# A change to a kernel

A Trainium2 kernel in raw Bass. Each change is traced through the code before it is run; then its result is given, and at the end why.

## The inputs

From the reference program:

~~~python
kernel_name = 'mk_adj_preln_d2_adj_r2_5f3689'
~~~

The reference program's inputs, by name, type and shape:

~~~text
x: float32 [4096, 128]
adj: float32 [4096, 4096]
L0_gnn_weight: float32 [128, 128]
L0_gnn_bias: float32 [128]
L1_gnn_context: float32 [4096, 256]
L1_gnn_W_common: float32 [128, 256]
L1_gnn_w_left: float32 [128]
L1_gnn_b_left: float32 []
L1_gnn_w_right: float32 [128]
L1_gnn_b_right: float32 []
~~~

## The kernel

This version passes the check below. Parts that the changes do not touch are left out, as marked.

~~~python
# ... lines 1 to 3 stand in the diff
F32 = mybir.dt.float32
F16 = mybir.dt.float16
BF16 = mybir.dt.bfloat16
I8 = mybir.dt.int8
ALU = mybir.AluOpType
ACT = mybir.ActivationFunctionType
AX_X = mybir.AxisListType.X
RMAX = bass.bass_isa.ReduceOp.max
P = 128
Q = 32
NQ = P // Q
L = 4
CH = L * P
XSLOTS = 4
# ... lines 18 to 23 stand in the diff
ARTANH_CLIP = 1.0 - 1e-7
LN_EPS = 1e-5
SLOPE = 0.2
SCALE = 4096.0
class Steps:
    def __init__(self, eng, sem, base=0):
        self.eng, self.sem, self.base, self.n = eng, sem, base, 0
    def __call__(self, ins):
        self.n += 1
        ins.then_inc(self.sem, 1)
        self.eng.wait_ge(self.sem, self.base + self.n)
def bass_two_graph_layers(nc, x, adj, weight, bias, context, w_common, w_left, b_left, w_right, b_right, out):
    N, D = x.shape
    C = context.shape[1]
    NK = N // P
    NC = N // CH
    TH = NC * HALVES
    GW = 2 * D + 2
    assert D == P and NC % 2 == 0 and NC >= 4 and w_common.shape == (P, C)
    with ExitStack() as ctx:
        def sb(name, shape, dt):
            return ctx.enter_context(nc.sbuf_tensor(name, shape, dt))
        def sem(name):
            return ctx.enter_context(nc.semaphore(name))
        mask = sb("mask", [P, NC, NK, CH], I8)
        h2_room = sb("h2_room", [P, NK * D * 4], I8)
        phase_1_bytes = NK * D * 4 + XSLOTS * CH * L * 4 + TSLOTS * CH * 4
        phase_2_bytes = 2 * NK * GW * 2 + 3 * 2 * L * CH * 2
        room = sb("room", [P, max(phase_1_bytes, phase_2_bytes) + CH * 4], I8)
        relu_u = sb("relu_u", [P, L, D], F32)
# ... lines 54 to 67 stand in the diff
            for s in shape:
                n *= s
            v = tensor[:, offset:offset + n * size].bitcast(dt)
            if len(shape) == 2:
                v = v.rearrange("p (a b) -> p a b", a=shape[0])
            if len(shape) == 3:
                v = v.rearrange("p (a b c) -> p a b c", a=shape[0], b=shape[1])
            return v
        o = 0
        xt = view(room, o, [NK, D], F32)
        o += NK * D * 4
        loaded = view(room, o, [XSLOTS, L * NQ, L * Q], F32)
        o += XSLOTS * CH * L * 4
        turned = view(room, o, [TSLOTS, CH], F32)
# ... lines 82 to 100 left out
        neg_part = view(h2_room, o, [2, GW], F32)
        o += 2 * GW * 4
        y = view(h2_room, o, [L, D], F32)
        o += L * D * 4
        x1k = view(h2_room, o, [L, D], F32)
        nl = [nl_even, nl_odd]
        scratch = mask[:, :, :, :].rearrange("p c k i -> p (c k i)")
        place = [NK * CH]
        for n, slots in enumerate((pos, neg, pos, neg)):
            slots.append(view(scratch, n * L * CH * 2, [L, CH], BF16))
        def tmp(shape):
            n = 4
            for d in shape:
                n *= d
# ... lines 115 to 138 stand in the diff
        zeroed, ident_made, powers_made = sem("ident_zeroed"), sem("ident_made"), sem("powers_made")
        adj_in = [sem(f"adj_loaded_{s}") for s in range(XSLOTS)]
        block_turned, block_multiplied, half_signed = sem("block_turned"), sem("block_multiplied"), sem("half_signed")
        dve_step, pool_step, weight_heads, weights_summed = (sem("dve_step"), sem("pool_step"), sem("weight_heads"),
# ... lines 143 to 149 stand in the diff
        mx_done, mx_squared, mx_copied = sem("mx_done"), sem("mx_squared"), sem("mx_copied")
        roots_asked, roots_done = sem("roots_asked"), sem("roots_done")
# ... lines 152 to 162 stand in the diff
        shrunk_ready, tanh_ready = sem("shrunk_ready"), sem("tanh_ready")
        xk_loaded, x1_ready, x1_stored = sem("xk_loaded"), sem("x1_ready"), sem("x1_stored")
        var_ready, std_ready, norm2_ready, h2_ready = (sem("var_ready"), sem("std_ready"), sem("norm2_ready"),
# ... lines 166 to 179 left out
        x_l, cx_l = (t.rearrange("(s b l q) d -> l b q s d", b=NQ, l=L, q=Q) for t in (x, context))
# ... lines 181 to 201 left out
        def by_l(t, l, j=None):
            v = t.rearrange("p (s l) d -> p l s d", l=L)[:, l]
            return v if j is None else v[:, j * L:(j + 1) * L]
# ... lines 205 to 207 left out
        groups = [(u // 2, u % 2, [L * s + u // 2 for s in range(L * (u % 2), L * (u % 2) + L)])
                  for u in range(NK // L)]
        NG = len(groups)
        assert NK // L // 2 == L
# ... lines 212 to 221 stand in the diff
                for b in range(NQ):
                    sp.dma_start(os[b], xk[b * Q:(b + 1) * Q]).then_inc(x1_stored, 16)
            def load_x(p):
                if not (isinstance(p, int) and p == 0):
                    sp.wait_ge(x1_stored, p * (16 * NQ))
                    sp.wait_ge(h2_ready, p)
                xs = pick(x_n, p)
                for b in range(NQ):
                    sp.dma_start(xk[b * Q:(b + 1) * Q], xs[b]).then_inc(xk_loaded, 16)
            def load(c, _):
                rows = pick(adj_n, c)
                for g in range(NC):
                    if not (isinstance(c, int) and c == 0 and g < XSLOTS):
                        sp.wait_ge(block_turned, c * NK + L * (g - XSLOTS + 1))
# ... lines 236 to 241 stand in the diff
                        load_x(c - 1)
            chunked(sp, load)
            store_x1(NC - 2)
            load_x(NC - 1)
            def neg_left_row(c, parity):
                sp.dma_start(nl[parity], (nl_dram[c * L:(c + 1) * L] if isinstance(c, int) else
                                          nl_dram[bass.ds(c * L, L)]).rearrange("(a l) p -> a (l p)", a=1)
                             .broadcast_to([P, CH])).then_inc(nl_loaded[parity], 16)
            def rows_out(p):
                os = pick(out_n, p)
                for b in range(NQ):
                    sp.dma_start(x1k[b * Q:(b + 1) * Q], os[b]).then_inc(x1_loaded, 16)
# ... lines 254 to 266 left out
            sp.wait_ge(x1_stored, NC * 16 * NQ)
# ... lines 268 to 273 left out
            rows_out(NC - 2)
            rows_out(NC - 1)
# ... lines 276 to 281 stand in the diff
            pool.wait_ge(zeroed, 1)
            nc.gpsimd.affine_select(out=ident[:], in_=ident[:], compare_op=ALU.not_equal, fill=1.0, base=0,
                                    pattern=[[-1, P]], channel_multiplier=1).then_inc(ident_made, 1)
            pool.dma_start(Wc, w_common).then_inc(context_weights_in, 16)
            for n, w in enumerate((w_left, w_right)):
                pool.dma_start(wlr[:, n:n + 1], w.rearrange("(d a) -> d a", a=1)).then_inc(context_weights_in, 16)
            for n, w in enumerate((b_left, b_right)):
                pool.dma_start(wlr[:, 2 + n:3 + n], w.broadcast_to([P, 1])).then_inc(context_weights_in, 16)
            pool.wait_ge(powers_made, 1)
            inv_root, root = (powers[:, n:n + 1] for n in (0, L))
            def power(dst, src, exponent):
                n = src.shape[1]
                return nc.gpsimd.tensor_tensor(dst, src, exponent.broadcast_to([P, n]), ALU.pow)
            pool.wait_ge(bias_summed, 1)
            power(post[:, 1:2], post[:, 0:1], root)
            power(post[:, 3:4], post[:, 0:1], inv_root).then_inc(bias_powers, 1)
# ... lines 298 to 324 stand in the diff
            pool.wait_ge(weight_cols, 1)
            for g in range(NC):
                ks, place_of = (slice(n * L, n * L + L) for n in (g, (g - 1) % NC))
                scaled, head, rest = h2[:, place_of, :], G[0][:, ks, 0:D], G[0][:, ks, D:2 * D]
# ... lines 329 to 339 left out
            def last_steps(c, parity):
# ... lines 341 to 348 left out
                pool.wait_ge(x1_loaded, c * (16 * NQ) + 16 * NQ)
                nc.gpsimd.tensor_tensor(y, y, x1k, ALU.add).then_inc(y_ready, 1)
            chunked(pool, last_steps)
        @block.tensor
        def _(pe):
            pe.wait_ge(ident_made, 1)
            pe.wait_ge(weights_in, 16 * 3)
            pe.transpose(ps_W[:, 0:P], W_in, ident[:]).then_inc(small_turned, 1)
# ... lines 357 to 367 stand in the diff
                    pe.wait_ge(h_ready, L * (u + 1))
                    if u >= 2:
                        pe.wait_ge(hT_copied, u - 1)
                    for n, k in enumerate(groups[u][2]):
                        mm = pe.transpose(ps_hT[u % 2][:, n * P:(n + 1) * P], h[:, k, :], ident[:])
                    mm.then_inc(hT_turned, 1)
                if u >= 1:
                    t = u - 1
                    pe.wait_ge(hT_copied, t + 1)
                    if t >= 2:
# ... lines 378 to 405 stand in the diff
                    pe.wait_ge(relu_ready, p)
                    pe.wait_ge(u_squared, p)
                for l in range(L):
                    mm = pe.transpose(support[:, l, :], support_T[:, l * P:(l + 1) * P], ident[:])
                mm.then_inc(support_turned, 1)
            def product(c, parity):
                number = isinstance(c, int)
                if not number or c >= 2:
                    pe.wait_ge(support_copied, c - 1)
                for k in range(NK):
                    pe.wait_ge(block_turned, c * NK + k + 1)
                    if number and c == 0:
                        pe.wait_ge(xt_ready, k + 1)
                    pe.matmul(acc[parity], xt[:, k, :], turned[:, k % TSLOTS, :],
# ... lines 420 to 428 stand in the diff
                number = isinstance(c, int)
                for g in range(NC):
                    pe.wait_ge(parts_ready, c * NC + g + 1)
                    for t in range(L):
# ... lines 433 to 439 left out
                        for kk in range(L):
# ... lines 441 to 444 left out
                            for w, part in ((0, neg), (1, pos)):
                                mm = pe.matmul(ps[:, 2 * t + w, 0:GW], part[slot(c, g)][:, kk, t * P:(t + 1) * P],
                                               G[w][:, k, :], start=(k == 0), stop=(k == NK - 1))
                        if g == NC - 1:
                            mm.then_inc(rows_summed, 1)
                        elif t == L - 1:
                            mm.then_inc(parts_used, 1)
            chunked(pe, attend)
        @block.scalar
        def _(act):
# ... lines 455 to 464 stand in the diff
                    act.wait_ge(mx_done, u - 1)
                nc.scalar.activation(hT[:, u % 2, :], ps_hT[u % 2], ACT.Copy).then_inc(hT_copied, 1)
# ... lines 467 to 475 stand in the diff
                    nc.scalar.activation(h[:, k, :], x_in[:, k, :], ACT.Relu, bias=sv[:, 3, k:k + 1],
                                         scale=sv[:, 2, k:k + 1]).then_inc(h_ready, 1)
                if u >= 1:
                    copy_hT(u - 1)
                if u >= 2:
                    copy_mx(u - 2)
# ... lines 482 to 508 stand in the diff
                    act.wait_ge(block_multiplied, p * NK + NK)
                    if not (isinstance(p, int) and p == 0):
                        act.wait_ge(support_turned, p)
                    nc.scalar.activation(support_T[:], acc_of[0], ACT.Copy).then_inc(support_copied, 1)
                def squares():
                    act.wait_ge(relu_ready, p + 1)
                    nc.scalar.activation(sq1, support, ACT.Square).then_inc(u_squared, 1)
                    nc.scalar.activation(sq2, relu_u[:], ACT.Square).then_inc(relu_squared, 1)
                def tanh():
                    act.wait_ge(shrunk_ready, p + 1)
                    nc.scalar.activation(post[:, 28:32], post[:, 24:28], ACT.Tanh).then_inc(tanh_ready, 1)
                def normed():
                    act.wait_ge(norm2_ready, p + 1)
                    if isinstance(p, int) and p == NC - 1:
                        act.wait_ge(rest0_ready, 1)
                    for l in range(L):
                        dst = (h2[:, row + l, :] if isinstance(p, int) else
                               h2[:, bass.ds(row + l, 1), :].rearrange("p o d -> p (o d)"))
                        ins = nc.scalar.activation(dst, xk[:, l, :], ACT.Relu, bias=post[:, 36 + l:37 + l],
                                                   scale=post[:, 48 + l:49 + l])
                    ins.then_inc(h2_ready, 1)
                return {0: copy, 4: squares, 8: tanh, 13: normed}
            acc_of = [None]
            def signs(c, parity):
                number = isinstance(c, int)
# ... lines 534 to 549 stand in the diff
            acc_of[0] = acc[1]
            last = post_steps(NC - 1)
            last[0]()
            last[4]()
            def edges(c, parity):
                number = isinstance(c, int)
                mc = mask[:, c] if number else mask[:, bass.ds(c, 1)].rearrange("p o k i -> p (o k) i")
                for g in range(NC):
                    if number and c == 0:
                        act.wait_ge(h2_ready, g + 1)
                        for k in range(g * L, g * L + L):
                            nc.scalar.activation(G[1][:, k, 0:D], h2[:, k, :], ACT.Copy,
                                                 scale=s1_col[:, k:k + 1]).then_inc(head_ready, 1)
# ... lines 563 to 572 left out
                    nc.scalar.activation(neg[slot(c, g)], mc[:, g * L:(g + 1) * L, :], ACT.Relu,
                                         scale=4.0).then_inc(edges_ready, 1)
# ... lines 575 to 590 left out
            def scale_rows(p):
                for t in range(L):
# ... lines 593 to 595 left out
                    nc.scalar.activation(neg_part[:, t % 2, :], ps[:, 2 * t, 0:GW], ACT.Copy,
                                         scale=cols(b_col, p * L + t, 1)).then_inc(neg_scaled, 1)
# ... lines 598 to 601 left out
        def _(dve):
            v = nc.vector
            step = Steps(dve, dve_step)
            def affine0(l):
                dve.wait_ge(rstd0_ready, l + 1)
                v.scalar_tensor_tensor(out=cols_l(sv[:, 3, :], l), in0=by_l(mv0, l)[:, :, 0], scalar=-1.0,
                                       in1=cols_l(sv[:, 2, :], l), op0=ALU.mult, op1=ALU.mult).then_inc(
                    affine_ready, 1)
            for l in range(L):
                dve.wait_ge(x_in_sem[l], 16 * NQ)
                ks = range(l, NK, L)
# ... lines 613 to 617 left out
                for k in ks:
                    ins = v.bn_aggr(mv0[:, k, :], stats0[:, k, :])
# ... lines 620 to 641 stand in the diff
                    dve.wait_ge(h_squared, u + 1)
                    v.reduce_sum(cols_l(sv[:, 5, :], l, j), by_l(x_in, l, j), AX_X)
                if u >= 2:
                    l, j, ks = groups[u - 2]
# ... lines 646 to 654 stand in the diff
                step(v.tensor_scalar(p, n, cap, None, ALU.min))
                v.tensor_scalar(lo, p, 1.0, None, ALU.add)
                v.tensor_scalar(hi, p, -1.0, 1.0, ALU.mult, ALU.add).then_inc(act_asked, 1)
# ... lines 658 to 663 left out
                dve.wait_ge(act_done, asked)
                step(v.tensor_tensor(lo, lo, hi, ALU.subtract))
                step(v.scalar_tensor_tensor(out=s, in0=lo, scalar=-0.5, in1=s, op0=ALU.mult, op1=ALU.add))
                step(v.tensor_tensor(s, s, m, ALU.mult))
# ... lines 668 to 674 stand in the diff
            step(v.tensor_scalar(P1, sv[:, 11, :], MAX_NORM, None, ALU.min))
            step(v.tensor_tensor(X2, P1, P1, ALU.mult))
            step(v.tensor_tensor(P1, P1, sv[:, 25, :], ALU.mult))
            XY = sv[:, 16, :]
# ... lines 679 to 691 left out
            step(v.tensor_tensor(T2, A, B, ALU.mult))
            step(v.tensor_tensor(T2, T2, MB, ALU.mult))
            step(v.scalar_tensor_tensor(out=T1, in0=T2, scalar=2.0, in1=T1, op0=ALU.mult, op1=ALU.add))
# ... lines 695 to 739 stand in the diff
                chain = Steps(dve, dve_step, p * POST + step.n)
                UI, RN, INV, F, VN, TH_, TF, CO = (post[:, a:b] for a, b in (
                    (8, 12), (12, 16), (16, 20), (20, 24), (24, 28), (28, 32), (32, 36), (56, 60)))
                def relu():
                    dve.wait_ge(support_turned, p + 1)
                    v.tensor_scalar(relu_u[:], support, 0.0, None, ALU.max).then_inc(relu_ready, 1)
                def sums():
                    dve.wait_ge(u_squared, p + 1)
                    v.reduce_sum(post[:, 0:4], sq1, AX_X)
                    dve.wait_ge(relu_squared, p + 1)
                    chain(v.reduce_sum(post[:, 4:8], sq2, AX_X))
                    v.tensor_scalar(post[:, 0:8], post[:, 0:8], MIN_NORM2, None, ALU.max).then_inc(sums_ready, 1)
                def shrink():
                    dve.wait_ge(norms_ready, p + 1)
                    chain(v.tensor_scalar(F, UI, ARTANH_RIM, 1.0, ALU.mult, ALU.min))
                    v.tensor_tensor(VN, F, RN, ALU.mult).then_inc(shrunk_ready, 1)
                def residual():
                    dve.wait_ge(tanh_ready, p + 1)
                    v.reciprocal(INV, VN)
                    chain(v.scalar_tensor_tensor(out=TF, in0=TH_, scalar=MAX_NORM, in1=F, op0=ALU.min, op1=ALU.mult))
                    chain(v.tensor_tensor(CO, TF, INV, ALU.mult))
                    dve.wait_ge(xk_loaded, p * (16 * NQ) + 16 * NQ)
                    for l in range(L):
                        ins = v.scalar_tensor_tensor(out=xk[:, l, :], in0=relu_u[:, l, :], scalar=CO[:, l:l + 1],
                                                     in1=xk[:, l, :], op0=ALU.mult, op1=ALU.add)
                    ins.then_inc(x1_ready, 1)
                def spread():
                    dve.wait_ge(x1_ready, p + 1)
                    for l in range(L):
                        ins = v.bn_stats(stats[:, l, :], xk[:, l, :])
                    chain(ins)
                    v.memset(post[:, 61:62], 0.0)
                    for l in range(L):
                        ins = v.bn_aggr(mv[:, l, :], stats[:, l, :])
                    chain(ins)
                    v.tensor_scalar(post[:, 40:44], mv[:, :, 1], LN_EPS, None, ALU.add).then_inc(var_ready, 1)
                def affine():
                    dve.wait_ge(std_ready, p + 1)
                    if not first:
                        dve.wait_ge(h2_ready, p)
                    v.scalar_tensor_tensor(out=post[:, 36:40], in0=mv[:, :, 0], scalar=-1.0, in1=post[:, 48:52],
                                           op0=ALU.mult, op1=ALU.mult).then_inc(norm2_ready, 1)
                    chain_len[0] = chain.n
                return {6: relu, 10: sums, 14: shrink, 18: residual, 21: spread, 25: affine}
# ... lines 784 to 802 stand in the diff
            last = [f for _, f in sorted(post_steps(NC - 1).items())]
# ... lines 804 to 809 stand in the diff
            dve.wait_ge(weight_heads, 1)
            for w, s_col in ((0, s0_col), (1, s1_col)):
                ins = v.tensor_tensor(G[w][:, :, 2 * D + 1], s_col[:], G[w][:, :, 2 * D], ALU.subtract)
# ... lines 813 to 820 left out
            def split(c, parity):
                number = isinstance(c, int)
# ... lines 823 to 865 left out
def kernel(**inputs):
# ... lines 867 to 871 left out
    arrays, args = {}, []
    for name in _INS:
# ... lines 874 to 877 left out
        args.append(nc.dram_tensor(f"in_{name}_dram", a.shape, _mybir.dt.from_np(a.dtype), kind="ExternalInput").ap())
    for i, (shape, dtype) in enumerate(_OUTS):
        dt = _mybir.dt.from_np(_np.dtype(dtype))
        args.append(nc.dram_tensor(f"out_{i}_dram", shape, dt, kind="ExternalOutput").ap())
# ... lines 882 to 884 left out
~~~

## The check

Each version is built for the chip and then run in the instruction-level simulator with its race detector on. The run must end, and the outputs must be finite and agree with the reference within bounds. A version can fail by a data race, a semaphore race, a deadlock, NaN or inf, wrong values, a read of memory that it has not written, or a refusal by the build. The simulator fills memory that was never written with NaN and refuses most reads of bytes that still belong to an earlier tile. The race detector takes semaphore waits and drains, with what follows from them, as order. Queue order serves between TensorE's matmuls and transposes, except in the row-tile case below; on another engine it does not order a compute instruction's write after an earlier compute instruction's read, whatever the distance. It also counts as data races, when nothing orders them, two engines on one PSUM bank and 32-partition quadrant, reads included; two matmuls from different row tiles of one tiling mode into one bank and quadrant; and two Pool instructions in which different Q7 cores both read or both write the same 16 partitions, the cores being counted from each operand's start partition. A wait on an engine's compute instruction covers its earlier compute instructions. Most reads of SBUF or PSUM bytes last written under another tensor's name are refused, padding included.

## Change 1, to the kernel above

~~~diff
--- before.py
+++ after.py
@@ -1,3 +1,4 @@
+import math
 from contextlib import ExitStack
 import concourse.bass as bass
 from concourse import mybir
@@ -18,6 +19,8 @@
 HB = 2
 HALVES = L // HB
 TSLOTS = 4
+XT_AHEAD = 4
+BESIDE = 8
 MIN_NORM2 = 1e-30
 MAX_NORM = 1.0 - 1e-5
 ARTANH_RIM = 6.103033822758835
@@ -54,14 +57,14 @@
         xk = sb("xk", [P, L, D], F32)
         ident = sb("ident", [P, P], F32)
         r_col = sb("r_col", [P, NK], F32)
-        a_col = sb("a_col", [P, NK], F32)
-        b_col = sb("b_col", [P, NK], F32)
-        s1_col = sb("s1_col", [P, NK], F32)
-        s0_col = sb("s0_col", [P, NK], F32)
+        factors = sb("factors", [P, 4, NK], F32)
+        a_col, b_col, s1_col, s0_col = (factors[:, n, :] for n in range(4))
         post = sb("post", [P, 64], F32)
         stats = sb("stats", [P, L, 6], F32)
         mv = sb("mv", [P, L, 2], F32)
         powers = sb("powers", [P, 2 * L], F32)
+        euler = sb("euler", [P, 1], F32)
+        constants = sb("constants", [P, 3], F32)
         def view(tensor, offset, shape, dt):
             size = {F32: 4, F16: 2, BF16: 2}[dt]
             n = 1
@@ -115,24 +118,21 @@
             place[0] += n
             assert place[0] <= NC * NK * CH
             return view(scratch, place[0] - n, shape, F32)
-        x_in, h, mx, cx = tmp([NK, D]), tmp([NK, D]), tmp([NK, D]), tmp([NK, C])
-        W_in, WT, WTb, b_colv, hb_colv = tmp([D]), tmp([D]), tmp([1]), tmp([1]), tmp([1])
+        cx, v_rows, w_wide, lr, extreme = tmp([NK, C]), tmp([2, C]), tmp([2, P]), tmp([2, NK]), tmp([NK])
+        neg_l, wlr, Wc = tmp([NK]), tmp([4]), tmp([C])
+        x_in, h, mx = tmp([NK, D]), tmp([NK, D]), tmp([NK, D + 1])
+        W_in, WT, b_colv, hb_colv = tmp([D]), tmp([D + 1]), tmp([1]), tmp([1])
         bias_b, hb, b_sq = tmp([D]), tmp([D]), tmp([D])
-        Wc, wlr, vc = tmp([C]), tmp([4]), tmp([2, 2])
-        hT, cxT, fb = tmp([2, L * P]), tmp([2, L * P]), tmp([2, D])
+        hT, fb = tmp([2, L * P]), tmp([XT_AHEAD, D])
         stats0, mv0 = tmp([NK, 6]), tmp([NK, 2])
-        sv = tmp([26, NK])
-        nlT, l_col = tmp([P]), tmp([NK])
+        sv, table_cells = tmp([26, NK]), tmp([5])
+        products = x_in.rearrange("p k d -> p (k d)")[:, 0:BESIDE * C].rearrange("p (k c) -> p k c", c=C)
         ps = ctx.enter_context(nc.psum_tensor("ps", [P, 8, 512], F32))
         acc = [ps[:, 0, :], ps[:, 1, :]]
         support, sq1, sq2 = (ps[:, n, :].rearrange("p (l d) -> p l d", l=L) for n in (5, 6, 7))
         ps_hT = [ps[:, 0, :], ps[:, 1, :]]
-        ps_mx = [ps[:, n, :].rearrange("p (l d) -> p l d", l=L) for n in (2, 3)]
-        ps_mb = ps[:, 4, 0:NK]
-        ps_W, ps_v = ps[:, 5, 0:P + 1], ps[:, 5, P + 4:P + 8]
-        ps_lr = ps[:, 5, 256:256 + 2 * NK]
-        ps_cxT = [ps[:, 6, :], ps[:, 7, :]]
-        ps_nl = ps[:, 4, 128:128 + P]
+        ps_mx = [ps[:, n:n + 2, 0:2 * (D + 1)].rearrange("p n (a d) -> p n a d", a=2) for n in (2, 6)]
+        ps_v, ps_W = ps[:, 4, :], ps[:, 5, 0:P + 1]
         nl_dram = nc.dram_tensor("neg_left", (NK, P), F32, kind="Internal").ap()
         weights_in, context_weights_in = sem("weights_in"), sem("context_weights_in")
         x_in_sem, cx_in = [sem(f"x_loaded_{l}") for l in range(L)], [sem(f"context_loaded_{l}") for l in range(L)]
@@ -143,7 +143,7 @@
                                                             sem("weights_summed"))
         bias_summed, bias_powers, bias_tanh, bias_ready = (sem("bias_summed"), sem("bias_powers"), sem("bias_tanh"),
                                                            sem("bias_ready"))
-        small_turned, wt_copied, wtb_made = sem("small_turned"), sem("wt_copied"), sem("wtb_made")
+        small_turned, wt_copied, w_widened = sem("small_turned"), sem("wt_copied"), sem("w_widened")
         var0_ready, rstd0_ready, affine_ready, h_ready = (sem("var0_ready"), sem("rstd0_ready"), sem("affine_ready"),
                                                           sem("h_ready"))
         hT_turned, hT_copied, h_squared = sem("hT_turned"), sem("hT_copied"), sem("h_squared")
@@ -152,11 +152,8 @@
         act_asked, act_done = sem("act_asked"), sem("act_done")
         tangent_scales, fb_ready, xt_ready = sem("tangent_scales"), sem("fb_ready"), sem("xt_ready")
         v_made, v_copied = sem("v_made"), sem("v_copied")
-        cx_turned, cx_copied, lr_made = sem("context_turned"), sem("context_copied"), sem("lr_made")
-        rmax_part, rmax_all = sem("rmax_part"), sem("rmax_all")
-        nl_ready, nl_turned, nl_copied, nl_stored = (sem("nl_ready"), sem("nl_turned"), sem("nl_copied"),
-                                                     sem("nl_stored"))
-        expo_asked, expo_done = sem("expo_asked"), sem("expo_done")
+        beside_step, rmax_all, nl_stored, factors_ready = (sem("beside_step"), sem("rmax_all"), sem("nl_stored"),
+                                                           sem("factors_ready"))
         support_copied, support_turned = sem("support_copied"), sem("support_turned")
         relu_ready, u_squared, relu_squared = sem("relu_ready"), sem("u_squared"), sem("relu_squared")
         sums_ready, norms_ready = sem("sums_ready"), sem("norms_ready")
@@ -212,10 +209,11 @@
         block = ctx.enter_context(nc.Block())
         @block.sync
         def _(sp):
-            for t, src, into in ((x_in, x_l, x_in_sem), (cx, cx_l, cx_in)):
+            def load_nodes(t, src, into):
                 for l in range(L):
                     for b in range(NQ):
                         sp.dma_start(by_l(t, l)[b * Q:(b + 1) * Q], src[l, b]).then_inc(into[l], 16)
+            load_nodes(x_in, x_l, x_in_sem)
             def store_x1(p):
                 sp.wait_ge(x1_ready, p + 1)
                 os = pick(out_n, p)
@@ -236,6 +234,8 @@
                     for b in range(NQ):
                         sp.dma_start(loaded[b * Q:(b + 1) * Q, g % XSLOTS], rows[g, b]).then_inc(
                             adj_in[g % XSLOTS], 16)
+                    if isinstance(c, int) and c == 0 and g == XSLOTS - 1:
+                        load_nodes(cx, cx_l, cx_in)
                     if g == 1 and not (isinstance(c, int) and c < 2):
                         store_x1(c - 2)
                     if g == 3 and not (isinstance(c, int) and c < 1):
@@ -276,6 +276,9 @@
             sp.wait_ge(out_stored, NC * 16 * NQ)
         @block.gpsimd
         def _(pool):
+            nc.gpsimd.memset(euler[:], math.e)
+            for n, value in enumerate((SLOPE, SCALE, 0.0)):
+                nc.gpsimd.memset(constants[:, n:n + 1], value)
             nc.gpsimd.memset(powers[:, 0:L], -0.5)
             nc.gpsimd.memset(powers[:, L:2 * L], 0.5).then_inc(powers_made, 1)
             nc.gpsimd.memset(ident[:], 0.0).then_inc(zeroed, 1)
@@ -298,27 +301,85 @@
             for l in range(L):
                 pool.wait_ge(var0_ready, l + 1)
                 power(cols_l(sv[:, 2, :], l), cols_l(sv[:, 0, :], l), inv_root).then_inc(rstd0_ready, 1)
-            for u, (l, j, ks) in enumerate(groups):
-                pool.wait_ge(h_ready, L * (u + 1))
-                nc.gpsimd.tensor_tensor(by_l(x_in, l, j), by_l(h, l, j), by_l(h, l, j), ALU.mult).then_inc(h_squared, 1)
-            for n, rows in enumerate((2, 1)):
-                pool.wait_ge(roots_asked, n + 1)
-                ss = sv[:, 5:5 + rows, :].rearrange("p a k -> p (a k)")
-                inv = sv[:, 24:24 + rows, :].rearrange("p a k -> p (a k)")
-                power(inv, ss, inv_root).then_inc(roots_done, 1)
-                pool.wait_ge(roots_done, 2 * n + 1)
-                power(ss, ss, root).then_inc(roots_done, 1)
-            pool.wait_ge(rmax_part, 1)
-            nc.gpsimd.partition_all_reduce(post[:, 63:64], post[:, 62:63], P, RMAX).then_inc(rmax_all, 1)
-            pool.wait_ge(nl_copied, 1)
-            pool.dma_start(nl_dram, nlT[0:NK, :]).then_inc(nl_stored, 16)
+            pool.wait_ge(context_weights_in, 16 * 5)
+            nc.gpsimd.tensor_copy(w_wide, wlr[:, 0:2].unsqueeze(2).broadcast_to([P, 2, P])).then_inc(w_widened, 1)
+            for u in range(NG + 2):
+                if u < NG:
+                    l, j, ks = groups[u]
+                    pool.wait_ge(h_ready, L * (u + 1))
+                    nc.gpsimd.tensor_tensor(by_l(x_in, l, j), by_l(h, l, j), by_l(h, l, j), ALU.mult).then_inc(
+                        h_squared, 1)
+                if u >= 2:
+                    l, j, ks = groups[u - 2]
+                    pool.wait_ge(mx_copied, u - 1)
+                    pool.wait_ge(h_squared, u - 1)
+                    got = by_l(mx, l, j)[:, :, 0:D]
+                    nc.gpsimd.tensor_tensor(by_l(h, l, j), got, got, ALU.mult).then_inc(mx_squared, 1)
+            side = Steps(pool, beside_step)
+            def left_or_right(w, part):
+                ks = slice(part * BESIDE, (part + 1) * BESIDE)
+                if w == 0 and part == 0:
+                    pool.wait_ge(v_copied, 1)
+                    pool.wait_ge(roots_asked, 1)
+                    for l in range(L):
+                        pool.wait_ge(cx_in[l], 16 * NQ)
+                side(nc.gpsimd.tensor_tensor(products, cx[:, ks, :],
+                                             v_rows[:, w, :].unsqueeze(1).broadcast_to([P, BESIDE, C]), ALU.mult))
+                n = C // 2
+                while n:
+                    dst = products[:, :, 0:n] if n > 1 else lr[:, w, ks].unsqueeze(2)
+                    side(nc.gpsimd.tensor_tensor(dst, products[:, :, 0:n], products[:, :, n:2 * n], ALU.add))
+                    n //= 2
+            def exponents():
+                tt = nc.gpsimd.tensor_tensor
+                side(tt(r_col[:], lr[:, 1, :], wlr[:, 3:4].broadcast_to([P, NK]), ALU.add))
+                side(tt(lr[:, 0, :], lr[:, 0, :], wlr[:, 2:3].broadcast_to([P, NK]), ALU.add))
+                side(tt(neg_l, constants[:, 2:3].broadcast_to([P, NK]), lr[:, 0, :], ALU.subtract))
+                pool.dma_start(nl_dram.rearrange("k p -> p k"), neg_l, allow_slow_non_contiguous=True).then_inc(
+                    nl_stored, 16)
+                for k in range(1, NK):
+                    so_far = r_col[:, 0:1] if k == 1 else extreme[:, k % 2:k % 2 + 1]
+                    side(nc.gpsimd.tensor_scalar(extreme[:, 1 - k % 2:2 - k % 2], r_col[:, k:k + 1], so_far, None,
+                                                 ALU.max))
+                nc.gpsimd.partition_all_reduce(extreme[:, 2:3], extreme[:, NK % 2:NK % 2 + 1], P, RMAX).then_inc(rmax_all, 1)
+                pool.wait_ge(rmax_all, 1)
+                R = extreme[:, 2:3].broadcast_to([P, NK])
+                side(tt(a_col, lr[:, 0, :], R, ALU.add))
+                side(tt(s1_col, r_col[:], R, ALU.subtract))
+                side(tt(b_col, a_col, constants[:, 0:1].broadcast_to([P, NK]), ALU.mult))
+                side(tt(s0_col, s1_col, constants[:, 0:1].broadcast_to([P, NK]), ALU.mult))
+                nc.gpsimd.tensor_scalar(lr[:, 0, :], a_col, 0.0, None, ALU.max)
+                side(nc.gpsimd.tensor_scalar(extreme, a_col, 0.0, SLOPE, ALU.min, ALU.mult))
+                side(tt(lr[:, 0, :], lr[:, 0, :], extreme, ALU.add))
+                side(tt(a_col, a_col, lr[:, 0, :], ALU.subtract))
+                side(tt(b_col, b_col, lr[:, 0, :], ALU.subtract))
+            def exponentials(n):
+                two = factors[:, 2 * n:2 * n + 2, :].rearrange("p a k -> p (a k)")
+                side(nc.gpsimd.tensor_tensor(two, euler[:].broadcast_to([P, 2 * NK]), two, ALU.pow))
+                if n == 1:
+                    nc.gpsimd.tensor_tensor(two, two, constants[:, 1:2].broadcast_to([P, 2 * NK]), ALU.mult).then_inc(
+                        factors_ready, 1)
+                    pool.wait_ge(nl_stored, 16)
+            parts = [(left_or_right, (w, part)) for w in range(2) for part in range(NK // BESIDE)]
+            parts += [(exponents, ()), (exponentials, (0,)), (exponentials, (1,))]
+            def beside(n=1):
+                for _ in range(n):
+                    if parts:
+                        f, args = parts.pop(0)
+                        f(*args)
+            beside(4)
             def norms(p):
                 pool.wait_ge(sums_ready, p + 1)
                 nc.gpsimd.tensor_tensor(post[:, 8:16], post[:, 0:8], powers[:], ALU.pow).then_inc(norms_ready, 1)
             def inverse_std(p):
                 pool.wait_ge(var_ready, p + 1)
                 nc.gpsimd.tensor_tensor(post[:, 48:52], post[:, 40:44], powers[:, 0:L], ALU.pow).then_inc(std_ready, 1)
-            with pool.Fori(0, NC - 1) as p:
+            for p in range(4):
+                norms(p)
+                beside()
+                inverse_std(p)
+                beside()
+            with pool.Fori(4, NC - 1) as p:
                 norms(p)
                 inverse_std(p)
             norms(NC - 1)
@@ -357,11 +418,9 @@
             pe.wait_ge(bias_ready, 1)
             pe.matmul(ps_W[:, P:P + 1], W_in, hb_colv, start=True, stop=True).then_inc(small_turned, 1)
             pe.wait_ge(wt_copied, 1)
-            pe.wait_ge(wtb_made, 1)
-            pe.wait_ge(context_weights_in, 16 * 5)
-            for hf in range(2):
-                mm = pe.matmul(ps_v[:, 2 * hf:2 * hf + 2], Wc[:, hf * P:(hf + 1) * P], wlr[:, 0:2], start=True,
-                               stop=True)
+            pe.wait_ge(w_widened, 1)
+            for w in range(2):
+                mm = pe.matmul(ps_v[:, w * C:(w + 1) * C], w_wide[:, w, :], Wc, start=True, stop=True)
             mm.then_inc(v_made, 1)
             for u in range(NG + 1):
                 if u < NG:
@@ -378,28 +437,8 @@
                         pe.wait_ge(mx_copied, t - 1)
                     for n, k in enumerate(groups[t][2]):
                         lhs = hT[:, t % 2, n * P:(n + 1) * P]
-                        pe.matmul(ps_mx[t % 2][:, n, :], lhs, WT, start=True, stop=True)
-                        mm = pe.matmul(ps_mb[:, k:k + 1], lhs, WTb, start=True, stop=True)
+                        mm = pe.matmul(ps_mx[t % 2][:, n // 2, n % 2, :], lhs, WT, start=True, stop=True)
                     mm.then_inc(mx_done, 1)
-            pe.wait_ge(v_copied, 1)
-            for l in range(L):
-                pe.wait_ge(cx_in[l], 16 * NQ)
-            for u in range(NK // 2 + 1):
-                if u < NK // 2:
-                    if u >= 2:
-                        pe.wait_ge(cx_copied, u - 1)
-                    for n in range(4):
-                        mm = pe.transpose(ps_cxT[u % 2][:, n * P:(n + 1) * P],
-                                          cx[:, 2 * u + n // 2, (n % 2) * P:(n % 2 + 1) * P], ident[:])
-                    mm.then_inc(cx_turned, 1)
-                if u >= 1:
-                    t = u - 1
-                    pe.wait_ge(cx_copied, t + 1)
-                    for n in range(4):
-                        k = 2 * t + n // 2
-                        mm = pe.matmul(ps_lr[:, 2 * k:2 * k + 2], cxT[:, t % 2, n * P:(n + 1) * P],
-                                       vc[:, n % 2, :], start=(n % 2 == 0), stop=(n % 2 == 1))
-            mm.then_inc(lr_made, 1)
             def turn_support(p):
                 pe.wait_ge(support_copied, p + 1)
                 if not (isinstance(p, int) and p == 0):
@@ -420,9 +459,6 @@
                               start=(k == 0), stop=(k == NK - 1)).then_inc(block_multiplied, 1)
                     if k == 4 and not (number and c == 0):
                         turn_support(c - 1)
-                    if k == 8 and number and c == 0:
-                        pe.wait_ge(nl_ready, 1)
-                        pe.transpose(ps_nl[0:NK, :], sv[:, 23, :], ident[:]).then_inc(nl_turned, 1)
             chunked(pe, product)
             turn_support(NC - 1)
             def attend(c, parity):
@@ -455,10 +491,10 @@
             act.dma_start(W_in, weight).then_inc(weights_in, 16)
             act.dma_start(b_colv, bias.rearrange("(d a) -> d a", a=1)).then_inc(weights_in, 16)
             act.dma_start(bias_b, bias.rearrange("(a d) -> a d", a=1).broadcast_to([P, D])).then_inc(weights_in, 16)
-            act.wait_ge(small_turned, 1)
-            nc.scalar.activation(WT, ps_W[:, 0:P], ACT.Copy).then_inc(wt_copied, 1)
             act.wait_ge(bias_powers, 1)
             nc.scalar.activation(post[:, 2:3], post[:, 1:2], ACT.Tanh).then_inc(bias_tanh, 1)
+            act.wait_ge(small_turned, 2)
+            nc.scalar.activation(WT, ps_W, ACT.Copy).then_inc(wt_copied, 1)
             def copy_hT(u):
                 act.wait_ge(hT_turned, u + 1)
                 if u >= 2:
@@ -467,9 +503,8 @@
             def copy_mx(u):
                 l, j, ks = groups[u]
                 act.wait_ge(mx_done, u + 1)
-                act.wait_ge(h_squared, u + 1)
-                nc.scalar.activation(by_l(h, l, j), ps_mx[u % 2], ACT.Square).then_inc(mx_squared, 1)
-                nc.scalar.activation(by_l(mx, l, j), ps_mx[u % 2], ACT.Copy).then_inc(mx_copied, 1)
+                nc.scalar.activation(by_l(mx, l, j).rearrange("p (n a) d -> p n a d", a=2), ps_mx[u % 2],
+                                     ACT.Copy).then_inc(mx_copied, 1)
             for u, (l, j, ks) in enumerate(groups):
                 act.wait_ge(affine_ready, l + 1)
                 for k in ks:
@@ -482,27 +517,24 @@
             copy_hT(NG - 1)
             copy_mx(NG - 2)
             copy_mx(NG - 1)
-            def copy_cx(u):
-                act.wait_ge(cx_turned, u + 1)
-                nc.scalar.activation(cxT[:, u % 2, :], ps_cxT[u % 2], ACT.Copy).then_inc(cx_copied, 1)
             act.wait_ge(v_made, 1)
-            nc.scalar.activation(vc.rearrange("p a b -> p (a b)"), ps_v, ACT.Copy).then_inc(v_copied, 1)
-            todo = list(range(NK // 2))
-            def some_cx(n):
-                for _ in range(n):
-                    copy_cx(todo.pop(0))
-            some_cx(4)
-            for n, (fn, row, rows) in enumerate(((ACT.Ln, 8, 2), (ACT.Tanh, 11, 1), (ACT.Ln, 8, 2))):
-                act.wait_ge(act_asked, n + 1)
-                nc.scalar.activation(sv[:, row:row + rows, :], sv[:, row:row + rows, :], fn).then_inc(act_done, 1)
-                if n < 2:
-                    some_cx(2 if n == 0 else 8)
-            some_cx(len(todo))
+            nc.scalar.activation(v_rows.rearrange("p a b -> p (a b)"), ps_v, ACT.Copy).then_inc(v_copied, 1)
+            act.wait_ge(powers_made, 1)
+            for n, (asked, count, fn, row, rows, done) in enumerate((
+                    (roots_asked, 1, ACT.Sqrt, 5, 2, roots_done), (act_asked, 1, ACT.Ln, 8, 2, act_done),
+                    (act_asked, 2, ACT.Tanh, 11, 1, act_done), (roots_asked, 2, ACT.Sqrt, 5, 1, roots_done),
+                    (act_asked, 3, ACT.Ln, 8, 2, act_done))):
+                nc.scalar.activation(table_cells[:, n:n + 1], powers[:, L:L + 1], fn)
+                act.wait_ge(asked, count)
+                nc.scalar.activation(sv[:, row:row + rows, :], sv[:, row:row + rows, :], fn).then_inc(done, 1)
+            def bias_part(k):
+                if k >= XT_AHEAD:
+                    act.wait_ge(xt_ready, k - XT_AHEAD + 1)
+                nc.scalar.activation(fb[:, k % XT_AHEAD, :], hb, ACT.Copy, scale=sv[:, 14, k:k + 1]).then_inc(
+                    fb_ready, 1)
             act.wait_ge(tangent_scales, 1)
-            for k in range(NK):
-                if k >= 2:
-                    act.wait_ge(xt_ready, k - 1)
-                nc.scalar.activation(fb[:, k % 2, :], hb, ACT.Copy, scale=sv[:, 14, k:k + 1]).then_inc(fb_ready, 1)
+            for k in range(XT_AHEAD):
+                bias_part(k)
             def post_steps(p):
                 row = p * L
                 def copy():
@@ -534,16 +566,14 @@
                 acc_of[0] = acc[1 - parity]
                 steps = {} if number and c == 0 else post_steps(c - 1)
                 mc = mask[:, c] if number else mask[:, bass.ds(c, 1)].rearrange("p o k i -> p (o k) i")
-                if number and c == 1:
-                    act.wait_ge(nl_stored, 16)
                 for half in range(TH):
                     act.wait_ge(block_turned, c * NK + HB * (half + 1))
                     slots = half % HALVES * HB
                     nc.scalar.activation(mc[:, half * HB:(half + 1) * HB, :], turned[:, slots:slots + HB, :],
                                          ACT.Sign).then_inc(half_signed, 1)
-                    if number and c == 0 and half == 8:
-                        act.wait_ge(expo_asked, 1)
-                        nc.scalar.activation(sv[:, 16:20, :], sv[:, 16:20, :], ACT.Exp).then_inc(expo_done, 1)
+                    if number and c == 0:
+                        for k in range(XT_AHEAD + half * HB, min(NK, XT_AHEAD + (half + 1) * HB)):
+                            bias_part(k)
                     if half in steps:
                         steps[half]()
             chunked(act, signs)
@@ -620,22 +650,33 @@
                 step(ins)
                 v.tensor_scalar(cols_l(sv[:, 0, :], l), by_l(mv0, l)[:, :, 1], LN_EPS, None, ALU.add).then_inc(
                     var0_ready, 1)
+                if l == 1:
+                    dve.wait_ge(bias_tanh, 1)
+                    step(v.scalar_tensor_tensor(out=post[:, 4:5], in0=post[:, 2:3], scalar=MAX_NORM,
+                                                in1=post[:, 3:4], op0=ALU.min, op1=ALU.mult))
+                    v.tensor_scalar(hb_colv, b_colv, post[:, 4:5], None, ALU.mult).then_inc(bias_ready, 1)
                 if l == 0:
                     dve.wait_ge(weights_in, 16 * 3)
                     step(v.tensor_tensor(b_sq, bias_b, bias_b, ALU.mult))
                     step(v.reduce_sum(post[:, 0:1], b_sq, AX_X))
                     v.tensor_scalar(post[:, 0:1], post[:, 0:1], MIN_NORM2, None, ALU.max).then_inc(bias_summed, 1)
             affine0(L - 1)
-            dve.wait_ge(bias_tanh, 1)
-            step(v.scalar_tensor_tensor(out=post[:, 4:5], in0=post[:, 2:3], scalar=MAX_NORM, in1=post[:, 3:4],
-                                        op0=ALU.min, op1=ALU.mult))
-            v.tensor_scalar(hb_colv, b_colv, post[:, 4:5], None, ALU.mult).then_inc(bias_ready, 1)
             step(v.tensor_scalar(hb, bias_b, post[:, 4:5], None, ALU.mult))
             step(v.tensor_tensor(b_sq, hb, hb, ALU.mult))
             step(v.reduce_sum(post[:, 5:6], b_sq, AX_X))
             b2 = post[:, 5:6]
-            dve.wait_ge(small_turned, 2)
-            v.tensor_copy(WTb, ps_W[:, P:P + 1]).then_inc(wtb_made, 1)
+            def turn_block(c, k):
+                g, l = k // L, k % L
+                if l == 0:
+                    dve.wait_ge(adj_in[g % XSLOTS], c * (16 * NQ * NC // XSLOTS) + 16 * NQ * (g // XSLOTS + 1))
+                if not (isinstance(c, int) and c == 0 and k < TSLOTS):
+                    dve.wait_ge(block_multiplied, c * NK + k - TSLOTS + 1)
+                    if k % HB == 0:
+                        dve.wait_ge(half_signed, c * TH + (k - TSLOTS) // HB + 1)
+                v.transpose(
+                    turned[:, k % TSLOTS, :].rearrange("p (l b i) -> p b l i", l=L, b=NQ),
+                    loaded[:, g % XSLOTS, :, l * Q:(l + 1) * Q].rearrange("p (b l) q -> p b l q", b=NQ)).then_inc(
+                    block_turned, 1)
             for u in range(NG + 2):
                 if u < NG:
                     l, j, ks = groups[u]
@@ -646,9 +687,8 @@
                     dve.wait_ge(mx_squared, u - 1)
                     ins = v.reduce_sum(cols_l(sv[:, 6, :], l, j), by_l(h, l, j), AX_X)
             step(ins)
-            dve.wait_ge(mx_done, NG)
-            step(v.tensor_copy(sv[:, 7, :], ps_mb))
-            HN, MN, MB, P1, X2, T1, T2 = (sv[:, n, :] for n in (5, 6, 7, 10, 12, 13, 14))
+            HN, MN, P1, X2, T1, T2 = (sv[:, n, :] for n in (5, 6, 10, 12, 13, 14))
+            MB = mx[:, :, D]
             def artanh_over(n, inv, dst, cap, asked):
                 lo, hi = sv[:, 8, :], sv[:, 9, :]
                 p, q, s, m = sv[:, 15, :], sv[:, 20, :], sv[:, 21, :], sv[:, 22, :]
@@ -668,7 +708,10 @@
                 step(v.scalar_tensor_tensor(out=lo, in0=lo, scalar=0.5, in1=s, op0=ALU.mult, op1=ALU.add))
                 step(v.tensor_tensor(dst, lo, inv, ALU.mult))
             v.tensor_scalar(sv[:, 5:7, :], sv[:, 5:7, :], MIN_NORM2, None, ALU.max).then_inc(roots_asked, 1)
-            dve.wait_ge(roots_done, 2)
+            for k in range(TSLOTS):
+                turn_block(0, k)
+            dve.wait_ge(roots_done, 1)
+            step(v.reciprocal(sv[:, 24:26, :], sv[:, 5:7, :]))
             artanh_over(HN, sv[:, 24, :], T1, ARTANH_CLIP, 1)
             v.tensor_tensor(sv[:, 11, :], T1, MN, ALU.mult).then_inc(act_asked, 1)
             dve.wait_ge(act_done, 2)
@@ -695,45 +738,16 @@
             step(v.tensor_tensor(T2, B, B, ALU.mult))
             step(v.scalar_tensor_tensor(out=HN, in0=T2, scalar=b2, in1=T1, op0=ALU.mult, op1=ALU.add))
             v.tensor_scalar(HN, HN, MIN_NORM2, None, ALU.max).then_inc(roots_asked, 1)
-            dve.wait_ge(roots_done, 4)
+            dve.wait_ge(roots_done, 2)
+            step(v.reciprocal(sv[:, 24, :], HN))
             artanh_over(HN, sv[:, 24, :], T1, MAX_NORM, 3)
             v.tensor_tensor(T2, B, T1, ALU.mult)
             v.tensor_tensor(T1, A, T1, ALU.mult).then_inc(tangent_scales, 1)
             dve.wait_ge(tangent_scales, 1)
-            for k in range(NK):
+            def tangent(k):
                 dve.wait_ge(fb_ready, k + 1)
-                if k == 0:
-                    dve.wait_ge(mx_copied, NC)
-                v.scalar_tensor_tensor(out=xt[:, k, :], in0=mx[:, k, :], scalar=T1[:, k:k + 1], in1=fb[:, k % 2, :],
-                                       op0=ALU.mult, op1=ALU.add).then_inc(xt_ready, 1)
-            E1, E0, EA, EB = (sv[:, n, :] for n in (16, 17, 18, 19))
-            R = post[:, 63:64]
-            def left_right():
-                lr = ps_lr.rearrange("p (k w) -> p w k", w=2)
-                dve.wait_ge(lr_made, 1)
-                dve.wait_ge(context_weights_in, 16 * 5)
-                v.tensor_scalar(r_col[:], lr[:, 1], wlr[:, 3:4], None, ALU.add)
-                step(v.tensor_scalar(l_col, lr[:, 0], wlr[:, 2:3], None, ALU.add))
-                v.tensor_scalar(sv[:, 23, :], l_col, -1.0, None, ALU.mult).then_inc(nl_ready, 1)
-                v.reduce_max(post[:, 62:63], r_col[:], AX_X).then_inc(rmax_part, 1)
-            def exponents():
-                dve.wait_ge(nl_turned, 1)
-                v.tensor_copy(nlT[0:NK, :], ps_nl[0:NK, :]).then_inc(nl_copied, 1)
-                dve.wait_ge(rmax_all, 1)
-                v.tensor_scalar(EA, l_col, R, None, ALU.add)
-                step(v.tensor_scalar(E1, r_col[:], R, None, ALU.subtract))
-                v.tensor_scalar(E0, E1, SLOPE, None, ALU.mult)
-                step(v.tensor_scalar(EB, EA, SLOPE, None, ALU.mult))
-                step(v.tensor_tensor(sv[:, 13, :], EA, EB, ALU.max))
-                v.tensor_tensor(EA, EA, sv[:, 13, :], ALU.subtract)
-                v.tensor_tensor(EB, EB, sv[:, 13, :], ALU.subtract).then_inc(expo_asked, 1)
-            def weights():
-                dve.wait_ge(expo_done, 1)
-                v.tensor_copy(a_col[:], EA)
-                v.tensor_copy(b_col[:], EB)
-                v.tensor_scalar(s1_col[:], E1, SCALE, None, ALU.mult)
-                step(v.tensor_scalar(s0_col[:], E0, SCALE, None, ALU.mult))
-            at_chunk_0 = {4: left_right, 12: exponents, 24: weights}
+                v.scalar_tensor_tensor(out=xt[:, k, :], in0=mx[:, k, 0:D], scalar=T1[:, k:k + 1],
+                                       in1=fb[:, k % XT_AHEAD, :], op0=ALU.mult, op1=ALU.add).then_inc(xt_ready, 1)
             POST = 6
             def post_steps(p):
                 first = isinstance(p, int) and p == 0
@@ -784,19 +798,12 @@
             chain_len = [0]
             def turn(c, parity):
                 number = isinstance(c, int)
-                steps = at_chunk_0 if number and c == 0 else post_steps(c - 1)
+                steps = {} if number and c == 0 else post_steps(c - 1)
                 for k in range(NK):
-                    g, l = k // L, k % L
-                    if l == 0:
-                        dve.wait_ge(adj_in[g % XSLOTS], c * (16 * NQ * NC // XSLOTS) + 16 * NQ * (g // XSLOTS + 1))
                     if not (number and c == 0 and k < TSLOTS):
-                        dve.wait_ge(block_multiplied, c * NK + k - TSLOTS + 1)
-                        if k % HB == 0:
-                            dve.wait_ge(half_signed, c * TH + (k - TSLOTS) // HB + 1)
-                    v.transpose(
-                        turned[:, k % TSLOTS, :].rearrange("p (l b i) -> p b l i", l=L, b=NQ),
-                        loaded[:, g % XSLOTS, :, l * Q:(l + 1) * Q].rearrange("p (b l) q -> p b l q", b=NQ)).then_inc(
-                        block_turned, 1)
+                        turn_block(c, k)
+                    if number and c == 0:
+                        tangent(k)
                     if k in steps:
                         steps[k]()
             chunked(dve, turn)
@@ -804,6 +811,7 @@
             last.pop(0)()
             last.pop(0)()
             dve.wait_ge(block_multiplied, NC * NK)
+            dve.wait_ge(factors_ready, 1)
             for w, s_col in ((0, s0_col), (1, s1_col)):
                 ins = v.tensor_copy(G[w][:, :, 2 * D], s_col[:])
             ins.then_inc(weight_heads, 1)
~~~

### Trace

1. Hunks in diff order.
 - Header: adds `math`, `XT_AHEAD = 4`, `BESIDE = 8`.
 - SBUF: `a_col`..`s0_col` become views of `factors`; `euler` and `constants` are new.
 - Scratch: the `tmp` list is reordered with `cx` first. `mx` and `WT` grow to D+1 columns, `fb` gets 4 slots, and `products` overlays `x_in`. `ps_mx` moves to banks 2,3 and 6,7, `ps_v` to bank 4.
 - Semaphores: the context-turn, `lr`, `nl_turned` and `expo` groups go; `w_widened`, `beside_step` and `factors_ready` arrive.
 - Sync: the `cx` loads move after adjacency slot 3 of chunk 0.
 - Pool: takes over the squares of `mx`, both context products, the exponents and the exponentials, partly between `norms(p)` and `inverse_std(p)` for p = 0..3.
 - PE: one 129-column matmul per k, wide `ps_v` matmuls, no context transposes.
 - ACT: copies `ps_W` whole, square roots on ACT, `bias_part`, and the wait on `nl_stored` at c == 1 is gone.
 - DVE: the bias part moves to l == 1, `turn_block` and `tangent` run interleaved, `at_chunk_0` is gone, and a `factors_ready` wait is added.

2. Sizes. `assert NK // L // 2 == L` gives NK = 32, hence N = 4096 and NC = 8. The removed context loop cuts each k into two halves of P, so C = 256. `scratch` is the whole mask, 8 × 32 × 512 = 131072 bytes per partition, and `place` starts at NK * CH = 16384 and rises. In order: `cx` 32768 bytes, to 49152; `v_rows` 2048, to 51200; `w_wide` 1024, to 52224; `lr`, `extreme`, `neg_l`, `wlr` and `Wc` end at 53776. `x_in`, `h` and `mx` (16512) end at 103056. The rest is 512+516+4+4, 1536, 4096, 2048, 768+256, 3328 and 20, ending at 116144. The assert holds.

3. PSUM. Does a D+1 output cross a bank? Each bank holds two groups of 129 columns, 258 of 512. `ps_v` is 2 × 256 = 512 columns, exactly bank 4, and each matmul covers 256. The second `start=True` in bank 4 clears bits, not data, as the Trainium skill's PSUM page states. The same holds for `ps_W`'s last column beside its transpose. No partial sum is open in either case.

4. Start-up order. ACT waits `small_turned` 2 before WT. That needs `bias_ready`, which DVE gives at l == 1 after `bias_tanh`; ACT issues this before its wait. `bias_tanh` needs `bias_powers`, which Pool gives after `bias_summed` at DVE's l == 0. No cycle appears. `v_made` needs `w_widened`, which Pool gives after the `context_weights_in` and `var0_ready` waits, neither of which depends on PE.

5. Squares. Pool writes `by_l(h, l, j)` after `mx_copied` u-1. That follows `mx_done`, `hT_copied` and the PE transposes that read h. DVE reads it after `mx_squared`. `MB = mx[:, :, D]` is written by ACT's copy, and DVE reaches it through `mx_squared`, which followed `mx_copied`. `products` overwrites `x_in` only after `roots_asked` 1, which follows both DVE sums. These close.

6. Interleave at chunk 0. Could `bias_part` and `tangent` lock? First trips: ACT makes fb 0..3; DVE does tangent(0..3), with blocks 0..3 turned earlier. ACT half 0 signs and then makes k = 4, 5 after `xt_ready` 1 and 2. DVE at k = 4 waits `block_multiplied` 1 and `half_signed` 1, then `fb_ready` 5. Middle, half 6: k = 16, 17 need `xt_ready` 13 and 14, while `block_turned` 14 needs, of the tangents, only earlier ones. Last, half 14 and 15: the range is capped by NK, empty from half 14. No cycle. The `cx` loads come after adjacency g = 3, before any waited load, so they are issued too.

7. Pool's part list. `parts` has 4 entries for w = 0, 4 for w = 1, then exponents and two exponentials, 11 in all. `beside(4)` takes w = 0. Then p = 0 takes (1,0) and (1,1), p = 1 takes (1,2) and (1,3), p = 2 takes exponents and exponentials(0), p = 3 takes exponentials(1). The Fori from 4 to 6 and the last call keep the norms count. Counts agree.

8. When does that work run against the mask writes? `signs(c)` writes `mc = mask[:, c]`, bytes c*16384 up to (c+1)*16384. Chunk 1 writes 16384..32767, which in the new order is `cx` k = 0..15. In the old order that region was `x_in`. Half 0 of chunk 1 writes k = 0, 1 of the mask, bytes 16384..17407, exactly `cx[:, 0, :]`.
 Pool part (1,0) reads `cx[:, 0:8, :]`, bytes 16384..24575. It comes after `norms(0)`, whose `pool.wait_ge(sums_ready, 1)` is met only by DVE's `sums` at k = 10 of chunk 1.

9. Is there an order for that pair? ACT half 0 of chunk 1 waits only `block_turned` 32 + 2 = 34. DVE reaches 34 after k = 1 of chunk 1, before `sums` at k = 10. DVE's Pool waits up to there are `rstd0_ready`, `h_squared` and `mx_squared`, all before part (0,0). The removed `act.wait_ge(nl_stored, 16)` would have tied signs(1) to Pool's store; no printed ACT line replaces it. `norms_ready` is first waited at DVE k = 14, later than half 0. So nothing orders the ACT write before or after Pool's read.

10. Could the read still win? `sums_ready` at k = 10 needs `u_squared`, from ACT's `squares` at half 4 of chunk 1, which ACT issues after half 0's write. Pool's read therefore always starts after that write is issued, yet half 0's own `half_signed` is waited by DVE at k = 4, so that write may be ordered ahead of the read, with `cx` already overwritten. That corrects step 9 for half 0: ordered, but wrong data. For later halves: half 8 writes mask k = 16, 17, bytes 24576..25599, `cx[:, 8, :]`, which part (1,1) reads. Part (1,0) covers mask k = 0..15, halves 0..7. Halves 5..7 sit after `squares`, and Pool's read waits only on `sums_ready`, which DVE posts after `block_turned` 43; half 5 needs 44. Half 5 writes bytes 21504..22527, `cx[:, 5, :]`, unordered with Pool's read of part (1,0).

11. Other overlaps of the same kind: chunk 2 signs cover `cx` k = 16..31 against parts (1,2) and (1,3) at p = 1; chunk 3 covers `v_rows`, `lr`, `extreme` and `products`. The w = 0 parts have no wait tying them to signs(1) half 0 either.

12. Forecast: both overwritten context data and an unordered pair are present. The wrong numbers would show only in a comparison at the end. The unordered ACT write of `mask[:, 1]` and Pool read of `cx` arise in chunk 1 on every schedule, and the race detector meets them first. Printed lines elsewhere show no earlier stop.

Verdict before the run: it fails with a data race (chance of passing: 4 in 100).

### Result

The version failed with a data race.

~~~text
RaceCondition: Single-core race (core 0)
WRITE(mask) without proper synchronization with prior op READ(mask) which is Pool instruction #42, but this WRITE is only synchronized with Pool instructions through #41.
Prior Instruction I-832 :  PL TensorTensor wait:S[context_loaded_3]>=64 out=[dt.float32@mask_set+13444:[[32768, 128], [1, 2048]]] in=[dt.float32@mask_set+4096:[[32768, 128], [1, 2048]], dt.float32@mask_set+12288:[[32768, 128], [0, 8], [1, 256]]] op=AluOpType.mult  update:S[beside_step]++1
Current Instruction I-3171 : ACT Activation wait:S[block_turned]>=34 out=[dt.int8@mask_set+16384:[[131072, 128], [1, 1024]]] in=[dt.float32@room_set+12288:[[14912, 128], [1, 1024]], 0, 1, 0] func=ActivationFunctionType.Sign  update:S[half_signed]++1
~~~

## Trying a fix

Step 11 names this fault: its last sentence leaves the w = 0 parts unordered against `signs(1)` half 0. Pool #42, multiplying `cx` at 4 * 4096 = 16384 by `v_rows`, is part (0,0). ACT I-3171 overwrites those bytes after only `block_turned` 34. Late-used scratch must occupy late-signed chunks.

~~~diff
--- before.py
+++ after.py
@@ -109,5 +109,5 @@
         nl = [nl_even, nl_odd]
         scratch = mask[:, :, :, :].rearrange("p c k i -> p (c k i)")
-        place = [NK * CH]
+        place = [NC * NK * CH]
         for n, slots in enumerate((pos, neg, pos, neg)):
             slots.append(view(scratch, n * L * CH * 2, [L, CH], BF16))
@@ -116,7 +116,7 @@
             for d in shape:
                 n *= d
-            place[0] += n
-            assert place[0] <= NC * NK * CH
-            return view(scratch, place[0] - n, shape, F32)
+            place[0] -= n
+            assert place[0] >= NK * CH
+            return view(scratch, place[0], shape, F32)
         cx, v_rows, w_wide, lr, extreme = tmp([NK, C]), tmp([2, C]), tmp([2, P]), tmp([2, NK]), tmp([NK])
         neg_l, wlr, Wc = tmp([NK]), tmp([4]), tmp([C])
~~~

Placed downwards, `cx` fills chunks 6 and 7, `v_rows` through `Wc` lie in chunk 5, and `products` spans chunks 4 and 5. `norms(2)` carries the last product to ACT before `signs(4)`; the `nl_stored` wait precedes `inverse_std(3)`, which `normed` reaches before `signs(5)`. The lowest offset is 31312, above 16384. Start-up arrays below are finished before chunk 1. A fault hidden by the early stop remains the main risk, but a pass is likely. Chance of passing: 88 in 100.

The patched version passed the check.

The pass confirms that the downward layout closes the reported race and shows no fault behind it; the patched version was not run on a chip. The patch cures the lifetime clash with no added wait and gives up nothing of the change. "Late-used scratch must occupy late-signed chunks" is too strong: finishing the side parts before chunk 1, behind a wait, would also do, but would give up their overlap with the chunks.

## Why change 1 failed

The rule comes from the architecture page of the Trainium skill: engines synchronise only through semaphores. DVE's waits on Pool before the blocks that `signs(1)` half 0 needs reach no further than `mx_squared`. Before the change, `act.wait_ge(nl_stored, 16)` at `c == 1` held the sign writes behind Pool's store, and `x_in` was the first array in the scratch.

A chip would be harmed: even without the race, part (1,0) follows `norms(0)` and reads `cx[:, 0, :]` after half 0 has overwritten it.

The trace in hindsight. The forecast was right. Steps 8 and 9 decided it: the new place of `cx` under `mask[:, 1]`, and DVE's Pool waits all lying before part (0,0). Step 11 names the reported pair.

Step 9 is false for the pair it draws: "nothing orders the ACT write before or after Pool's read". For part (1,0) and half 0, DVE at k = 4 of chunk 1 waits `half_signed` 17, before it posts `sums_ready` 1, so the write comes first. Step 10 corrects this, but its "may be ordered ahead" is certain.

The result settles the w = 0 race. The overwritten context data and the half 5 race of step 10 were not run to a verdict; the patched version has neither.

To carry over. When scratch overlays a buffer filled chunk by chunk and a temporary gets another place, work on it is moved later or a wait is removed, compute each temporary's byte range. Check that its last use, read or write, is ordered before the chunk that overwrites that range.
